# A change to a kernel

A Trainium2 kernel in raw Bass. Each change is traced through the code before it is run; then its result is given, and at the end why.

## The inputs

From the reference program:

~~~python
kernel_name = 'mk_gnn_resnorm_d2_gnn_r8_3e3e88'
~~~

The reference program's inputs, by name, type and shape:

~~~text
x: float32 [6250, 256]
src: int32 [200000]
dst: int32 [200000]
edge_attr_64: float32 [200000, 64]
edge_weight: float32 [200000]
L0_gnn_W_edge: float32 [64, 64]
L0_gnn_W_n2m: float32 [128, 256]
L0_gnn_Wq: float32 [128, 128]
L0_gnn_bq: float32 [128]
L0_gnn_Wk: float32 [128, 128]
L0_gnn_bk: float32 [128]
L0_gnn_Wv: float32 [128, 128]
L0_gnn_bv: float32 [128]
L0_gnn_We: float32 [128, 64]
L0_gnn_Wskip: float32 [128, 128]
L0_gnn_bskip: float32 [128]
L0_gnn_Wbeta: float32 [1, 384]
L0_gnn_W_m2n: float32 [256, 128]
L1_gnn_wq: float32 [256, 256]
L1_gnn_bq: float32 [256]
L1_gnn_wk: float32 [256, 256]
L1_gnn_bk: float32 [256]
L1_gnn_wv: float32 [256, 256]
L1_gnn_bv: float32 [256]
L1_gnn_ws: float32 [256, 256]
L1_gnn_bs: float32 [256]
L1_gnn_we: float32 [1, 1]
L1_gnn_be: float32 [1]
L1_gnn_g1: float32 [256]
L1_gnn_b1: float32 [256]
L1_gnn_g2: float32 [256]
L1_gnn_b2: float32 [256]
L1_gnn_w_ff1: float32 [256, 512]
L1_gnn_b_ff1: float32 [512]
L1_gnn_w_ff2: float32 [512, 256]
L1_gnn_b_ff2: float32 [256]
~~~

## The kernel

This version passes the check below. Parts that the changes do not touch are left out, as marked.

~~~python
from contextlib import ExitStack
import numpy as np
import concourse.bass as bass
from concourse import mybir
F32, BF16, I32 = mybir.dt.float32, mybir.dt.bfloat16, mybir.dt.int32
ALU = mybir.AluOpType
ACT = mybir.ActivationFunctionType
ENGINE = mybir.EngineType
AX = mybir.AxisListType
P = 128
N, E, D = 6250, 200000, 256
DM, DR, HEADS = 128, 64, 4
OUTC = DM // HEADS
NW = -(-N // P)
NP = NW * P
JT = 4
SUPER = JT * P
NS = -(-E // SUPER)
# ... lines 19 to 21 left out
NC = -(-(NS + NW - 1) // CH)
NPAIR = NC * CH
SG = -(-NS // P)
# ... lines 25 to 27 left out
OHS = 4
LEAD = 5
SUMMED = (((), (), (0,), (1, 2), (3,), (4, 5), (6,), (7,)),
          ((), (), (0,), (1,), (2, 3), (4,), (5, 6), (7,)))
ONE_HOTS = ((), (), (2, 3), (4,), (5, 6), (7,), (), ())
SLOTS = 2 * CH
# ... lines 34 to 39 stand in the diff
        eng.wait_ge(sem, value)
def stand_by(eng, gate, sem, value):
    if isinstance(value, int):
        after(eng, sem, value)
    else:
        eng.wait_ge(sem, value)
        eng.sem_inc(gate, 1)
def build(nc, a, out):
    ctx = ExitStack()
    with ctx:
        def sb(name, shape, dt=F32):
            return ctx.enter_context(nc.sbuf_tensor(name, shape, dt))
        def sem(name):
            return ctx.enter_context(nc.semaphore(name))
# ... lines 54 to 56 left out
        q0_d = dram("q0_d", (NW, P, DM))
        xr_d = dram("xr_d", (NW, P, DM))
# ... lines 59 to 63 left out
        ident = sb("ident", [P, P])
        iota_row = sb("iota_row", [P, P])
        iota_col = sb("iota_col", [P, 1])
        ones = sb("ones", [P, P])
        tri = sb("tri", [P, P])
# ... lines 69 to 73 left out
        w_n2m = sb("w_n2m", [P, 2, DM])
        w_qkvs = sb("w_qkvs", [P, 4 * DM])
        b_qkvs = sb("b_qkvs", [P, 4 * DM])
        w_edge = sb("w_edge", [DR, DR])
        w_et = sb("w_et", [DR, DM])
        w_c = sb("w_c", [P, DM])
        w_beta = sb("w_beta", [P, 3, DM])
        w_gate = sb("w_gate", [P, 2, DM])
# ... lines 82 to 93 left out
        sched = sb("sched", [P, SG, 3], I32)
        sched_w = sb("sched_w", [P, SG, 3], I32)
        sched_f = sb("sched_f", [P, SG, 3])
        n_win = sb("n_win", [P, SG])
        d_win = sb("d_win", [P, SG])
        start = sb("start", [P, SG])
        base_tab = sb("base_tab", [P, NPAIR])
        node_tab = sb("node_tab", [P, NPAIR])
        keep_tab = sb("keep_tab", [P, NPAIR])
        pair_tab = sb("pair_tab", [1, NPAIR, 4], I32)
        land_tab = sb("land_tab", [1, NPAIR, 2], I32)
        slot_tab = sb("slot_tab", [1, NPAIR], I32)
        start_tab = sb("start_tab", [1, SG * P], I32)
        src_all = sb("src_all", [P, NS * JT], I32)
        last_pair = sb("last_pair", [P, 4])
        last_int = sb("last_int", [1, P], I32)
        ps = ctx.enter_context(nc.psum_tensor("ps", [P, 8, 512], F32))
# ... lines 111 to 113 left out
        pair_no, t_of, w_of = [dst_row[b][:, 0:NPAIR].bitcast(F32) for b in range(3)]
        row_i, slot_i, even_i = (dst_row[3][0:1, 0:NPAIR], ea[0][0:1, 0:NPAIR].bitcast(I32),
                                 ea[1][0:1, 0:NPAIR].bitcast(I32))
        fresh, rest = ea[2][:, 0:NPAIR], ea[3][:, 0:NPAIR]
# ... lines 118 to 126 left out
        begun = oh_space[:, 0:SG * NPAIR].rearrange("p (g n) -> p g n", g=SG)
# ... lines 128 to 141 left out
        full = sb("full", [P, P])
# ... lines 143 to 159 left out
        msg_space = sb("msg", [P, OHS * JT * (DM + HEADS)])
        msg = [msg_space[:, b * JT * (DM + HEADS):(b + 1) * JT * (DM + HEADS)].rearrange("p (j n) -> p j n", j=JT)
               for b in range(OHS)]
        stepped = msg_space[:, 0:SG * NPAIR].rearrange("p (g n) -> p g n", g=SG)
# ... lines 164 to 166 left out
        def slot_buffers(*shape):
            bufs = []
            for b in range(U):
# ... lines 170 to 172 left out
                bufs.append(buf.rearrange("p (k n) -> p k n", n=shape[1]) if len(shape) == 2 else buf)
            return bufs
        def norm_buffers():
            return [slot_buffers(n) for n in (6, 2, 1, 1)]
        nrow, nacc, nsum, nres = slot_buffers(D), slot_buffers(D + 1), slot_buffers(D + 1), slot_buffers(D + 1)
        nT, nT2, nden = slot_buffers(4, P), slot_buffers(4, P), slot_buffers(HEADS)
        shared = list(used)
# ... lines 180 to 190 stand in the diff
        s_cst = sem("constants_and_windows_ready")
        s_start = sem("starts_ready")
        s_begun = sem("begun_and_last_ready")
        s_pairs = sem("pairs_and_last_ready")
        s_tab = sem("tables_ready")
        s_wcp, s_wc = sem("edge_weight_product"), sem("edge_weight_ready")
        s_phase = sem("phase_done")
        phases = [0]
        def end_phase(eng, n):
            eng.drain().then_inc(s_phase, 1)
            eng.wait_ge(s_phase, 5 * n)
        def held(ap, slot):
            return ap[:, bass.ds(slot, 1), :, :].rearrange("p o j n -> p (o j) n")
        def load_row(engine, ap, low=None, top=None, because=None):
# ... lines 205 to 209 left out
        def window(ap, w):
            return ap[bass.ds(w, 1)].rearrange("o p c -> (o p) c")
        def node_rows(ap, w):
            return ap[bass.ds(w * P, P), :]
        def slots(name):
            return [sem(f"{name}{b}") for b in range(U)]
        n0 = dict(load=slots("n0_loaded"), store=slots("n0_stored"), m=sem("n0_m"), mT=sem("n0_mT"),
                  big=sem("n0_projected"), kv=sem("n0_biased"))
        loaded = slots("n_loaded")
        n1 = dict(load=loaded, store=slots("n1_stored"), z=sem("n1_gate_sum"), en=sem("n1_gate_exp"),
                  mix=sem("n1_mixed"), tp=sem("n1_mixedT"), tc=sem("n1_mixedT_copied"), y=sem("n1_out"),
                  x1=sem("n1_x1"), xt=sem("n1_x1T"), xc=sem("n1_x1T_copied"),
                  q=sem("n1_qT"), qc=sem("n1_qT_copied"), qk=sem("n1_qk"), high=sem("n1_high"), low=sem("n1_low"), split=sem("n1_split"))
        def turns(b):
            return -(-(NW - b) // U)
        def loaded2(b, k):
            return 48 * (turns(b) + k)
        n2 = dict(load=loaded, store=slots("n2_stored"), mean=sem("n2_attention"), tp=sem("n2_T"),
# ... lines 228 to 231 left out
        roots2 = [(sem(f"n2_var{r}"), sem(f"n2_rstd{r}")) + tuple(bufs) for r, bufs in enumerate((norm_att, norm_ffn, norm_end))]
        def edge_sems(n):
# ... lines 234 to 236 left out
            s = {x: sem(f"l{n}_{x}") for x in names if n == 0 or x not in ("e", "added")}
            for x in ("gathered", "stored"):
                s[x] = [sem(f"l{n}_{x}{b}") for b in range(2)]
            return s
        s_l = [edge_sems(0), edge_sems(1)]
        for x in ("ld_row", "ld_q", "ld_ea"):
            s_l[0][x] = s_l[1][x] = [sem(f"{x}{b}") for b in range(PLACES)]
        s_kept = sem("sources_loaded_indices_kept")
        s_idx = [sem(f"ld_idx{st}") for st in range(CH)]
# ... lines 246 to 248 left out
        L0, L1 = Layer(), Layer()
        L0.s, L0.H, L0.D, L0.table, L0.q_d, L0.acc_d, L0.AW = s_l[0], HEADS, DM, kv_d, q0_d, acc0_d, DM + HEADS
        L1.s, L1.H, L1.D, L1.table, L1.q_d, L1.acc_d, L1.AW = s_l[1], 1, D, x1_d, q1_d, acc1_d, D + 1
        L0.oht, L0.qw = [b[:, 0:SUPER] for b in place], [b[:, SUPER:SUPER + DM] for b in place]
        L1.oht = [b[:, 0:HB].bitcast(BF16) for b in place]
        L1.qw = [b[:, HB:HB + 3 * (D + 1) // 2 + 1].bitcast(BF16)[:, 0:3 * (D + 1)] for b in place]
        L0.rows, L1.rows = kv_rows, x1_rows
        L0.summed, L1.summed = SUMMED
        L0.idx_before, L1.idx_before = 0, 16 * NC
        L0.loads_before, L1.loads_before = 0, 16 * NPAIR // PLACES
        L0.idx_sem, L1.idx_sem = s_idx, [s_idx[0]] * CH
        for L in (L0, L1):
            L.R = NI * L.H
        def chunks(eng, emit):
            emit(0, 0, True, False)
            for c in range(1, NC):
                emit(c, c % 2, True, True)
            emit(NC, NC % 2, False, True)
        def loads_done(L, c, st):
# ... lines 268 to 286 stand in the diff
                return ps[:, 2 * b, :]
            return ps[:, 2 * b:2 * b + 2, :].rearrange("p k n -> p (k n)")
        def e_ps(b):
            return ps[:, 2 * b + 1, :]
        def agg_ps(L, b):
            return ps[:, 4 + b, 0:L.AW]
        turn_ps = ps[:, 6, :]
        arr_ps, back_ps, so_ps = ps[:, 7, 0:P], ps[:, 7, P:P + 2 * NI], ps[:, 6, 3 * P:3 * P + HEADS]
# ... lines 295 to 329 stand in the diff
                def free_idx(c):
                    wait(s["masked"], c - 1)
                def load_idx(c, par, steps):
                    for st in steps:
                        wait(s_idx[st], 16 * c)
                        t = sp.value_load(pair_tab[0:1, CH * c + st, 0:1])
                        sp.dma_start(idx[par][:, st, :], a["idx"][bass.ds(t, 1)].rearrange("o p c -> (o p) c"))\
                          .then_inc(s_idx[st], 16)
                def keep_idx(c, par):
                    for st in range(CH):
                        wait(s_idx[st], 16 * (c + 1))
                    sp.dma_start(window(idx_d, c), idx[par][:, :, :].rearrange("p s j -> p (s j)")).then_inc(s_kept, 16)
                def load_idx_chunk(c, par):
                    wait(s_idx[0], L.idx_before + 16 * c)
                    sp.dma_start(idx[par][:, :, :].rearrange("p s j -> p (s j)"), window(idx_d, c)).then_inc(s_idx[0], 16)
# ... lines 345 to 370 left out
                def emit(c, par, scores, sums):
# ... lines 372 to 381 left out
                    for st in range(CH):
# ... lines 383 to 385 left out
                        if st == (1 if L is L0 else 2) and not last:
                            free_idx(c + 1)
                            if L is L0:
                                wait(s_kept, 16 * (c + 1))
# ... lines 390 to 396 left out
                for b in range(2):
                    sp.wait_ge(s["stored"][b], 16 * NPAIR // 2)
                sp.wait_ge(s_kept, 16 * (NC + 1))
            edge_loads(L0)
            end_phase(sp, 2)
            def n1_load(w, b, k):
                wait(n1["x1"], w - U + 1)
                sp.dma_start(nacc[b][:, 0:L0.AW], window(acc0_d, sp.value_load(last_int[0:1, bass.ds(w, 1)]))).then_inc(n1["load"][b], 16)
                sp.dma_start(nxr[b][:, :], window(xr_d, w)).then_inc(n1["load"][b], 16)
                sp.dma_start(nrow[b][:, :], node_rows(a["x"], w)).then_inc(n1["load"][b], 16)
            def n1_store_x1(w, b, k):
                wait(n1["x1"], w + 1)
                sp.dma_start(node_rows(x1_d, w), nres[b][:, 0:D]).then_inc(n1["store"][b], 16)
            def n1_store_q(w, b, k):
                wait(n1["split"], w + 1)
                sp.dma_start(window(q1_d, w).rearrange("p (k n) -> p k n", k=3), nq[b][:, :, :])\
# ... lines 413 to 419 stand in the diff
            def n2_load(w, b, k):
                wait(n2["tp"], w - U + 1)
                wait(n2["skip"], w - U + 1)
                wait(n2["load"][b], loaded2(b, k))
                sp.dma_start(nacc[b][:, :], window(acc1_d, sp.value_load(last_int[0:1, bass.ds(w, 1)]))).then_inc(n2["load"][b], 16)
                sp.dma_start(nrow[b][:, :], node_rows(x1_d, w)).then_inc(n2["load"][b], 16)
            def n2_load_again(w, b, k):
                wait(roots2[2][0], w - U + 1)
                wait(n2["load"][b], loaded2(b, k) + 32)
                sp.dma_start(nagain[b][:, :], node_rows(x1_d, w)).then_inc(n2["load"][b], 16)
            def n2_store(w, b, k):
                wait(n2["res"], w + 1)
                sp.dma_start(node_rows(out, w), nres[b][:, 0:D]).then_inc(n2["store"][b], 16)
            pipeline(sp, (n2_load, -2), (n2_load_again, 1), (n2_store, 6))
            for b in range(U):
                sp.wait_ge(n2["store"][b], 16 * turns(b))
        @block.gpsimd
        def _(pool):
# ... lines 438 to 440 left out
            pool.drain().then_inc(s_iota, 1)
# ... lines 442 to 470 left out
            for h in (HEADS, 1):
                pool.affine_select(out=sel_j[h][:, :], in_=sel_j[h][:, :], compare_op=ALU.is_ge, fill=0.0, base=h - 1,
                                   pattern=[[h, NI]], channel_multiplier=-1)
# ... lines 474 to 480 stand in the diff
                s = L.s
                summed = s["msg" if L is L0 else "agg"]
                starts = {}
                for t in range(NS):
# ... lines 485 to 491 stand in the diff
                    after(pool, s["gathered"][t % 2], 64 * (t // 2))
                    for j in range(JT):
                        pool.indirect_dma_start(
                            out=L.rows[:, t % SLOTS, j, 0:D], out_offset=None, in_=L.table,
                            in_offset=bass.IndirectOffsetOnAxis(ap=src_all[:, t * JT + j:t * JT + j + 1], axis=0))\
# ... lines 497 to 505 left out
            def n1_split(w, b, k):
# ... lines 507 to 509 left out
                pool.tensor_tensor(nq[b][:, 2, :], nlow[b][:, :], nq[b][:, 1, :], ALU.subtract).then_inc(n1["split"], 1)
# ... lines 511 to 516 left out
            def n2_skip(w, b, k):
                pool.wait_ge(n2["load"][b], loaded2(b, k) + 32)
                after(pool, roots2[0][0], w - U + 1)
                pool.tensor_tensor(nskip[b][:, :], nrow[b][:, :], rows1[:, BS, :], ALU.add).then_inc(n2["skip"], 1)
            def n2_x2_bias(w, b, k):
                pool.wait_ge(n2["x2"], w + 1)
                after(pool, roots2[1][0], w - U + 1)
                pool.tensor_tensor(nup[b][:, :], nx2[b][:, :], rows1[:, BF2, :], ALU.add).then_inc(n2["up"], 1)
            def n2_x1_bias(w, b, k):
                pool.wait_ge(n2["load"][b], loaded2(b, k + 1))
                pool.tensor_tensor(nagain[b][:, :], nagain[b][:, :], rows1[:, B2, :], ALU.add).then_inc(n2["end"], 1)
            pipeline(pool, (n2_skip, -1), (n2_x1_bias, 4), (n2_x2_bias, 2), (root(roots2[1]), 4), (root(roots2[0]), 1),
# ... lines 529 to 549 stand in the diff
                def spread_nodes(c, st):
                    c, st = c + st // CH, st % CH
                    g = CH * c + st
# ... lines 553 to 571 left out
                def messages(c, par, st):
                    wait(s["agg"], CH * c + st - OHS + 1)
                    act.activation(msg[st % OHS][:, :, :].rearrange("p j (h c) -> p j h c", h=HEADS)[:, :, :, OUTC],
                                   prob[par][:, st * JT:(st + 1) * JT, :], ACT.Copy).then_inc(s["msgp"], 1)
                def store(c, st):
# ... lines 577 to 579 left out
                    act.dma_start(window(L.acc_d, g), acc[st % ACCS][:, 0:L.AW]).then_inc(s["stored"][b], 16)
# ... lines 581 to 664 left out
            def n1_high(w, b, k):
                wait(n1["qk"], w + 1)
                act.activation(nq[b][:, 0, :], ps[:, 2 * b, 0:D + 1], ACT.Copy, scale=D ** -0.5).then_inc(n1["high"], 1)
# ... lines 668 to 685 left out
            pipeline(act, (n2_T, 0), (n2_gelu, 3), (n2_x2T, 2))
        @block.vector
        def _(v):
            v.wait_ge(s_iota, 1)
            v.tensor_scalar(ident[:, :], iota_row[:, :], iota_col[:, 0:1], None, ALU.is_equal)
# ... lines 691 to 777 stand in the diff
                slot = {}
                def first_node(c, par):
                    v.wait_ge(s["ld_row"][0], loads_done(L, c, 0))
                    v.tensor_tensor(rel_first[par][0:H, :], dst_row[0][0:H, 0:1], base_tab[0:H, bass.ds(CH * c, 1)],
                                    ALU.subtract).then_inc(s["first"], 1)
                def add_edges(c, par, st):
                    b = st % 2
                    kv = held(kv_rows, slot[CH * c + st]).rearrange("p j (m n) -> p j m n", m=2)
                    v.wait_ge(s["landed"], CH * c + st + 1)
                    v.wait_ge(s["e"], CH * c + st + 1)
                    v.tensor_tensor(kv, kv, e_ps(b).rearrange("p (j n) -> p j n", j=JT).unsqueeze(2)
                                    .to_broadcast([P, JT, 2, DM]), ALU.add).then_inc(s["added"], 1)
# ... lines 790 to 809 left out
                def mask(c, par):
                    for st in range(CH if L is L0 else 1):
                        v.wait_ge(L.idx_sem[st], L.idx_before + 16 * (c + 1))
                    dst = idx[par][:, :, 0:JT]
# ... lines 814 to 843 left out
                def scan_tiles(c, par):
# ... lines 845 to 850 left out
                    ends = (fwd[0:R, P - 1:P], bwd[0:R, 0:1], pen_r[0:R, 0:1], carry_r[0:R, 0:1])
# ... lines 852 to 882 left out
                def subtract(c, par):
# ... lines 884 to 1001 left out
            def n1_mean(w, b, k):
                v.wait_ge(n1["load"][b], 48 * (k + 1))
# ... lines 1004 to 1017 left out
            def n1_mix(w, b, k):
# ... lines 1019 to 1023 left out
                v.scalar_tensor_tensor(mixed[b], more_x[b], nz[b][:, 5:6], mean[b], ALU.mult, ALU.add)\
                 .then_inc(n1["mix"], 1)
            def n1_residual(w, b, k):
                v.wait_ge(n1["y"], w + 1)
# ... lines 1028 to 1034 stand in the diff
                v.wait_ge(n1["high"], w + 1)
                after(v, n1["split"], w - U + 1)
                v.scalar_tensor_tensor(nlow[b][:, :], ps[:, 2 * b, 0:D + 1], D ** -0.5, nq[b][:, 0, :],
                                       ALU.mult, ALU.subtract).then_inc(n1["low"], 1)
                yield
            pipeline(v, [(n1_norm, 3), (n1_mix, 1), (n1_mean, 0), (n1_residual, 2), (n1_low, 4)])
# ... lines 1041 to 1043 left out
            def n2_weights(w, b, k):
                v.wait_ge(n2["load"][b], loaded2(b, k) + 32)
# ... lines 1046 to 1048 left out
            def n2_mean(w, b, k):
                v.tensor_scalar(nsum[b][:, :], nacc[b][:, :], nden[b][:, 1:2], None, ALU.mult).then_inc(n2["mean"], 1)
# ... lines 1051 to 1070 left out
            def n2_norm2(w, b, k):
# ... lines 1072 to 1076 left out
                v.scalar_tensor_tensor(nend[b][:, :], nffn[b][:, :], rstd[b][:, 0:1], nagain[b][:, :], ALU.mult, ALU.add)
                yield from moments(nend[b][:, :], b, roots2[2])
            def n2_norm3(w, b, k):
                after(v, n2["store"][b], 16 * k)
                normal(nres[b][:, 0:D], nend[b][:, :], w, b, roots2[2]).then_inc(n2["res"], 1)
                yield
# ... lines 1083 to 1121 stand in the diff
                slot = {}
                def edge_keys(c, st):
                    c, st = c + st // CH, st % CH
                    g, b = CH * c + st, st % 2
                    if L is L0:
                        after(pe, s["added"], g - 1)
# ... lines 1128 to 1146 left out
                def bias_products(par, st):
                    if L is L1:
                        for j in range(JT):
                            n = st * JT + j
                            i = mm(qb_ps[par][:, 3 * n:3 * (n + 1)], L.oht[st % PLACES][:, j * P:(j + 1) * P],
                                   L.qw[st % PLACES][:, D::D + 1])
# ... lines 1153 to 1176 stand in the diff
                    pe.wait_ge(s["msg"], g + 1)
                    pe.wait_ge(s["msgp"], g + 1)
                    after(pe, s["acc"], g - 1)
                    summed = msg[st % OHS] if L is L0 else held(x1_rows, slot.pop(g))
                    for j in range(JT):
                        i = mm(agg_ps(L, b), oh[:, st % OHS, j, :], summed[:, j, :], j == 0, j == JT - 1)
# ... lines 1183 to 1260 left out
            def n2_T(w, b, k):
                pe.wait_ge(n2["mean"], w + 1)
                for m in range(4):
                    part = nsum[b] if m < 2 else nrow[b]
# ... lines 1265 to 1276 left out
            def n2_up(w, b, k):
                pe.wait_ge(n2["xc"], w + 1)
                for f in range(4):
                    for m in range(2):
                        i = mm(ps[:, 2 * b + 1, f * P:(f + 1) * P], w_f1[:, m, f * P:(f + 1) * P], nT[b][:, m, :],
                               m == 0, m == 1)
                i.then_inc(n2["u"], 1)
            def n2_down(w, b, k):
                pe.wait_ge(n2["g"], w + 1)
                for m in range(4):
# ... lines 1287 to 1293 stand in the diff
    def arr(v):
        return np.asarray(v)
    def halves(m):
        m = arr(m)
        return m.reshape(-1, P, m.shape[1]).transpose(1, 0, 2)
    x, src, dst = arr(x), arr(src), arr(dst)
# ... lines 1300 to 1308 left out
    before = np.full(EP, -1, dst.dtype)
# ... lines 1310 to 1312 left out
    sched = np.zeros((SG * P, 3), dst.dtype)
# ... lines 1314 to 1319 left out
    sched = sched.reshape(SG, P, 3).transpose(1, 0, 2)
    k1t = np.concatenate([arr(w["L1_gnn_wk"]).T, arr(w["L1_gnn_bk"])[:, None]], axis=1)
    arrays = {
        "xT": xp.T.reshape(2, P, NP).transpose(1, 0, 2), "x": xp, "idx": idx, "src": tiles(padded(src, 0)).transpose(1, 0, 2).reshape(P, NS * JT), "dst_row": dstp.reshape(NS, SUPER),
# ... lines 1324 to 1344 left out
~~~

## The check

Each version is built for the chip and then run in the instruction-level simulator with its race detector on. The run must end, and the outputs must be finite and agree with the reference within bounds. A version can fail by a data race, a semaphore race, a deadlock, NaN or inf, wrong values, a read of memory that it has not written, or a refusal by the build. The simulator fills memory that was never written with NaN and refuses most reads of bytes that still belong to an earlier tile. The race detector takes semaphore waits and drains, with what follows from them, as order. Queue order serves between TensorE's matmuls and transposes, except in the row-tile case below; on another engine it does not order a compute instruction's write after an earlier compute instruction's read, whatever the distance. It also counts as data races, when nothing orders them, two engines on one PSUM bank and 32-partition quadrant, reads included; two matmuls from different row tiles of one tiling mode into one bank and quadrant; and two Pool instructions in which different Q7 cores both read or both write the same 16 partitions, the cores being counted from each operand's start partition. A wait on an engine's compute instruction covers its earlier compute instructions. Most reads of SBUF or PSUM bytes last written under another tensor's name are refused, padding included.

## Change 1, to the kernel above

~~~diff
--- before.py
+++ after.py
@@ -34,6 +34,7 @@
 NO_NODE = 1 << 20
 BY_DVE = 2
 U = 4
+AT_COUNTS, AT_STARTS, AT_PAIRS, AT_LAST = 6, 14, 26, 38
 EPS = 1e-5
 def after(eng, sem, value):
     if not (isinstance(value, int) and value <= 0):
@@ -180,11 +181,16 @@
         nx, nh, nbig, nxr, nlow, nz = (slot_buffers(2, P), slot_buffers(D), slot_buffers(4 * DM), slot_buffers(DM),
                                        slot_buffers(D + 1), slot_buffers(8))
         norm_x1 = norm_buffers()
+        LB = 3
+        late = [msg_space[:, b * 640:(b + 1) * 640] for b in range(LB)]
+        lx = [t[:, 0:2 * P].rearrange("p (k n) -> p k n", n=P) for t in late]
+        lT, lq, lxr = [[t[:, k * P:(k + 1) * P] for t in late] for k in (2, 3, 4)]
         nq = [msg_space[:, b * 512:b * 512 + 512].bitcast(BF16)[:, 0:3 * (D + 1)].rearrange("p (k n) -> p k n", k=3) for b in range(U)]
         used[:] = shared
         nskip, natt, nx2, nup, nffn, nagain, nend = [slot_buffers(D) for _ in range(7)]
         norm_att, norm_ffn, norm_end = norm_buffers(), norm_buffers(), norm_buffers()
         s_w = sem("weights_loaded")
+        s_w0 = sem("first_weights_loaded")
         s_sched = sem("sched_loaded")
         s_iota = sem("iotas_ready")
         s_zst = sem("zeros_stored")
@@ -268,19 +274,27 @@
             return L.loads_before + 16 * (CH // PLACES * c + st // PLACES + 1)
         def more(c, st):
             return not (isinstance(c, int) and CH * c + st >= NPAIR)
-        def pipeline(eng, *items):
+        def late_turns(b):
+            return -(-(NW - b) // LB)
+        def late_loads(b, k):
+            return 16 * (turns(b) + k + 1)
+        def stored1(b, k):
+            return 32 * ((late_turns(b) if b < LB else 0) + k)
+        def pipeline(eng, *items, between=(), bufs=U):
             def step(n):
+                for part in between[n] if n in between else ():
+                    part()
                 for item in items:
                     at = []
                     for stage, lag in item if isinstance(item, list) else [item]:
                         if 0 <= n - lag < NW:
-                            k, b = divmod(n - lag, U)
+                            k, b = divmod(n - lag, bufs)
                             at.append(stage(n - lag, b, k))
                     while isinstance(item, list) and at:
                         at = [stage for stage in at if next(stage, "ended") != "ended"]
                         eng.drain()
             lags = [lag for item in items for stage, lag in (item if isinstance(item, list) else [item])]
-            for n in range(min(0, *lags), NW + max(lags)):
+            for n in range(min([0] + lags), NW + max(lags)):
                 step(n)
         def q_ps(L, b):
             if L.H == HEADS:
@@ -295,35 +309,45 @@
         qb_ps = [ps[:, 7, 208 + 3 * NI * b:208 + 3 * NI * (b + 1)] for b in range(2)]
         @block.sync
         def _(sp):
-            gate = sem("sp_gate")
             def wait(s, value):
-                stand_by(sp, gate, s, value)
-            sp.dma_start(sched[:, :, :], a["sched"]).then_inc(s_sched, 16)
+                after(sp, s, value)
+            first_loads = [
+                (w_n2m[:, :, :], a["w_n2m"]), (w_qkvs[:, :], a["w_qkvs"]),
+                (b_qkvs[:, :], a["b_qkvs"].partition_broadcast(P)),
+            ]
+            for dst, src in first_loads:
+                sp.dma_start(dst, src).then_inc(s_w0, 16)
+            assert len(first_loads) == N_FIRST
             loads = [
-                (w_n2m[:, :, :], a["w_n2m"]), (w_qkvs[:, :], a["w_qkvs"]), (w_edge[:, :], a["w_edge"]),
+                (w_edge[:, :], a["w_edge"]),
                 (w_et[:, :], a["w_et"]), (w_m2n[:, :], a["w_m2n"]), (w_q1[:, :, :], a["w_q1"]), (b_q1[:, :], a["b_q1"]),
                 (w_k1t[:, :, :], a["w_k1t"]), (w_v1[:, :, :], a["w_v1"]), (w_s1[:, :, :], a["w_s1"]),
                 (w_f1[:, :, :], a["w_f1"]), (b_f1[:, :], a["b_f1"]), (w_f2[:, :, :], a["w_f2"]),
-                (b_qkvs[:, :], a["b_qkvs"].partition_broadcast(P)),
                 (w_beta[:, :, :].rearrange("p k n -> p (k n)"), a["w_beta"].partition_broadcast(P)),
                 (rows1[:, :, :].rearrange("p k n -> p (k n)"), a["rows1"].partition_broadcast(P)),
                 (we_be[:, :], a["we_be"].partition_broadcast(P)),
             ]
-            for dst, src in loads:
-                sp.dma_start(dst, src).then_inc(s_w, 16)
-            assert len(loads) == N_WEIGHTS
-            sp.dma_start(src_all[:, :], a["src"]).then_inc(s_kept, 16)
+            def other_loads():
+                sp.dma_start(sched[:, :, :], a["sched"]).then_inc(s_sched, 16)
+                sp.dma_start(src_all[:, :], a["src"]).then_inc(s_kept, 16)
+                for dst, src in loads:
+                    sp.dma_start(dst, src).then_inc(s_w, 16)
+                assert len(loads) == N_WEIGHTS
             def n0_load(w, b, k):
                 wait(n0["m"], w - U + 1)
                 sp.dma_start(nx[b][:, :, :], a["xT"][:, :, bass.ds(w * P, P)]).then_inc(n0["load"][b], 16)
-            def n0_store_q(w, b, k):
-                wait(n0["kv"], w + 1)
-                sp.dma_start(window(q0_d, w), nbig[b][:, 0:DM]).then_inc(n0["store"][b], 16)
-            pipeline(sp, (n0_load, -3), (n0_store_q, 1))
-            for b in range(U):
-                sp.wait_ge(n0["store"][b], 48 * turns(b))
+            pipeline(sp, (n0_load, -3), between={1: [other_loads]})
+            sp.wait_ge(s_tab, 1)
+            def late_load(w, b, k):
+                wait(n0["m"], NW + w - LB + 1 if w >= LB else 0)
+                sp.dma_start(lx[b], a["xT"][:, :, bass.ds(w * P, P)]).then_inc(n0["load"][b], 16)
+            def late_store(w, b, k):
+                wait(n0["kv"], NW + w + 1)
+                sp.dma_start(window(q0_d, w), lq[b]).then_inc(n1["store"][b], 16)
+            pipeline(sp, (late_load, -2), (late_store, 1), bufs=LB)
+            for b in range(LB):
+                sp.wait_ge(n1["store"][b], 32 * late_turns(b))
             sp.wait_ge(s_zst, 32)
-            sp.wait_ge(s_tab, 1)
             end_phase(sp, 1)
             def edge_loads(L):
                 s = L.s
@@ -413,7 +437,7 @@
                   .then_inc(n1["store"][b], 16)
             pipeline(sp, (n1_load, -1), (n1_store_x1, 3), (n1_store_q, 4))
             for b in range(U):
-                sp.wait_ge(n1["store"][b], 32 * turns(b))
+                sp.wait_ge(n1["store"][b], stored1(b, turns(b)))
             end_phase(sp, 3)
             edge_loads(L1)
             end_phase(sp, 4)
@@ -474,7 +498,10 @@
             pool.drain().then_inc(s_iota, 1)
             pool.dma_start(acc0_d[NPAIR], zero_rows[:, 0:L0.AW]).then_inc(s_zst, 16)
             pool.dma_start(acc1_d[NPAIR], zero_rows[:, 0:L1.AW]).then_inc(s_zst, 16)
-            end_phase(pool, 1)
+            pool.drain().then_inc(s_phase, 1)
+            for b in range(U):
+                pool.wait_ge(n0["store"][b], 16 * turns(b))
+            pool.wait_ge(s_tab, 1)
             pool.wait_ge(s_kept, 16)
             gate = sem("pool_gate")
             def gathers(L):
@@ -485,7 +512,7 @@
                     if t % 8 == LEAD - 1:
                         k = t - LEAD + 1
                         starts.update(zip(range(k, k + 8), load_row(ENGINE.Pool, start_tab[0:1, k:k + 8], 0, NPAIR)))
-                    if t >= LEAD:
+                    if t >= (SLOTS if L is L0 else LEAD):
                         stand_by(pool, gate, s["score"], starts[t - LEAD + 1])
                     if t >= SLOTS:
                         stand_by(pool, gate, summed, starts.pop(t - SLOTS + 1))
@@ -529,21 +556,28 @@
                      (root(roots2[2]), 5))
         @block.scalar
         def _(act):
-            gate = sem("act_gate")
             def wait(s, value):
-                stand_by(act, gate, s, value)
-            act.wait_ge(s_iota, 2)
-            act.wait_ge(s_wcp, 1)
-            act.activation(w_c[0:DR, :], ps[0:DR, 7, 0:DM], ACT.Copy).then_inc(s_wc, 1)
+                after(act, s, value)
+            def edge_weight():
+                act.wait_ge(s_iota, 2)
+                act.wait_ge(s_wcp, 1)
+                act.activation(w_c[0:DR, :], ps[0:DR, 7, 0:DM], ACT.Copy).then_inc(s_wc, 1)
             def n0_messagesT(w, b, k):
                 wait(n0["m"], w + 1)
                 wait(n0["big"], w - U + 1)
-                act.activation(nT[b][:, 0, :], ps[:, 2 * b, 0:P], ACT.Copy).then_inc(n0["mT"], 1)
+                act.activation(nT[b][:, 0, :], ps[:, b, 0:P], ACT.Copy).then_inc(n0["mT"], 1)
             def n0_store_kv(w, b, k):
                 wait(n0["kv"], w + 1)
                 act.dma_start(node_rows(kv_d, w), nres[b][:, 0:2 * DM]).then_inc(n0["store"][b], 16)
-                act.dma_start(window(xr_d, w), nxr[b][:, :]).then_inc(n0["store"][b], 16)
-            pipeline(act, (n0_messagesT, 0), (n0_store_kv, 1))
+            pipeline(act, (n0_messagesT, 0), (n0_store_kv, 2), between={AT_LAST: [edge_weight]})
+            def late_messagesT(w, b, k):
+                wait(n0["m"], NW + w + 1)
+                wait(n0["big"], NW + w - LB + 1)
+                act.activation(lT[b], ps[:, b, 0:P], ACT.Copy).then_inc(n0["mT"], 1)
+            def late_store_xr(w, b, k):
+                wait(n0["kv"], NW + w + 1)
+                act.dma_start(window(xr_d, w), lxr[b]).then_inc(n1["store"][b], 16)
+            pipeline(act, (late_messagesT, 0), (late_store_xr, 2), bufs=LB)
             end_phase(act, 1)
             def edge(L):
                 s = L.s
@@ -691,87 +725,97 @@
             v.tensor_scalar(tri[:, :], iota_row[:, :], iota_col[:, 0:1], None, ALU.is_gt)
             v.memset(ones[:, :], 1.0)
             v.drain().then_inc(s_cst, 1)
-            v.wait_ge(s_sched, 16)
-            v.tensor_scalar(sched_w[:, :, :], sched[:, :, :], 7, None, ALU.arith_shift_right)
-            v.drain()
-            v.tensor_copy(sched_f[:, :, :], sched_w[:, :, :])
-            v.drain()
-            v.tensor_tensor(n_win[:, :], sched_f[:, :, 1], sched_f[:, :, 0], ALU.subtract)
-            v.tensor_tensor(d_win[:, :], sched_f[:, :, 0], sched_f[:, :, 2], ALU.subtract)
-            v.drain()
-            v.tensor_scalar(n_win[:, :], n_win[:, :], 1.0, None, ALU.add)
-            v.tensor_scalar(d_win[:, :], d_win[:, :], -1.0, None, ALU.add)
-            v.drain().then_inc(s_cst, 1)
-            v.wait_ge(s_start, 1)
-            v.tensor_copy(start[:, :], ps[:, 0, 0:SG])
-            v.drain()
-            for gcol in range(SG):
-                v.tensor_scalar(begun[:, gcol, :], pair_no[:, :], start[:, gcol:gcol + 1], None, ALU.is_ge)
-                v.tensor_scalar(stepped[:, gcol, :], pair_no[:, :], start[:, gcol:gcol + 1], d_win[:, gcol:gcol + 1],
-                                ALU.is_ge, ALU.mult)
-            v.drain().then_inc(s_begun, 1)
-            v.wait_ge(s_pairs, 1)
-            v.tensor_scalar(t_of[:, :], ps[:, 1, 0:NPAIR], -1.0, float(NS - 1), ALU.add, ALU.min)
-            v.tensor_tensor(w_of[:, :], pair_no[:, :], ps[:, 2, 0:NPAIR], ALU.add)
-            v.drain()
-            v.tensor_scalar(w_of[:, :], w_of[:, :], float(NW), None, ALU.min)
-            v.drain()
-            v.tensor_copy(start_tab[0:1, :], ps[0:1, 4, 0:SG * P])
-            v.tensor_scalar(base_tab[:, :], w_of[:, :], float(P), None, ALU.mult)
-            v.tensor_scalar(node_tab[:, :], w_of[:, :], float(P), iota_col[:, 0:1], ALU.mult, ALU.add)
-            v.memset(keep_tab[:, 0:1], 0.0)
-            v.tensor_tensor(keep_tab[:, 1:NPAIR], w_of[:, 1:NPAIR], w_of[:, 0:NPAIR - 1], ALU.is_equal)
-            v.tensor_scalar(begun[:, 0, :], w_of[:, :], iota_col[:, 0:1], None, ALU.is_le)
-            v.tensor_scalar(begun[:, 1, :], w_of[:, :], iota_col[:, 0:1], None, ALU.is_equal)
-            v.drain()
-            v.tensor_reduce(last_pair[:, 0:2], begun[:, 0:2, :], AX.X, ALU.add)
-            v.drain()
-            v.tensor_scalar(last_pair[:, 2:3], last_pair[:, 0:1], float(-1 - NPAIR), None, ALU.add)
-            v.tensor_scalar(last_pair[:, 1:2], last_pair[:, 1:2], 1.0, None, ALU.min)
-            v.drain()
-            v.tensor_tensor(last_pair[:, 3:4], last_pair[:, 2:3], last_pair[:, 1:2], ALU.mult)
-            v.drain()
-            v.tensor_scalar(last_pair[:, 0:1], last_pair[:, 3:4], float(NPAIR), None, ALU.add)
-            v.drain().then_inc(s_begun, 1)
-            v.wait_ge(s_pairs, 2)
-            v.tensor_copy(last_int[:, :], ps[0:1, 3, 0:P])
-            v.drain().then_inc(s_tab, 1)
-            v.wait_ge(s_iota, 2)
-            t0, new = t_of[0:1, :], fresh[0:1, :]
-            v.tensor_copy(pair_tab[0:1, :, 0], t0)
-            v.tensor_scalar(pair_tab[0:1, :, 1], w_of[0:1, :], float(NW - 1), None, ALU.min)
-            v.memset(fresh[0:1, 0:1], 0.0)
-            v.tensor_tensor(fresh[0:1, 1:NPAIR], t_of[0:1, 1:NPAIR], t_of[0:1, 0:NPAIR - 1], ALU.is_equal)
-            v.tensor_scalar(rest[0:1, :], t0, -1.0, float(NS), ALU.mult, ALU.add)
-            v.tensor_copy(row_i, t0)
-            v.drain()
-            v.tensor_tensor(new, new, rest[0:1, :], ALU.mult)
-            v.tensor_scalar(slot_i, row_i, SLOTS - 1, None, ALU.bitwise_and)
-            v.tensor_scalar(even_i, row_i, 1, None, ALU.arith_shift_right)
-            v.drain()
-            v.tensor_tensor(pair_tab[0:1, :, 2], t0, new, ALU.add)
-            v.tensor_copy(slot_tab[0:1, :], slot_i)
-            v.tensor_scalar(land_tab[0:1, :, 0], even_i, 64.0, 64.0, ALU.mult, ALU.add)
-            v.tensor_scalar(row_i, row_i, 1.0, None, ALU.add)
-            v.drain()
-            v.tensor_scalar(row_i, row_i, 1, None, ALU.arith_shift_right)
-            v.drain()
-            v.tensor_scalar(land_tab[0:1, :, 1], row_i, 64.0, 64.0, ALU.mult, ALU.max)
-            v.drain()
-            v.wait_ge(s_w, 16 * N_WEIGHTS)
-            v.tensor_tensor(w_gate[:, 0, :], w_beta[:, 0, :], w_beta[:, 2, :], ALU.add)
-            v.tensor_tensor(w_gate[:, 1, :], w_beta[:, 1, :], w_beta[:, 2, :], ALU.subtract)
+            def window_counts():
+                v.wait_ge(s_sched, 16)
+                v.tensor_scalar(sched_w[:, :, :], sched[:, :, :], 7, None, ALU.arith_shift_right)
+                v.drain()
+                v.tensor_copy(sched_f[:, :, :], sched_w[:, :, :])
+                v.drain()
+                v.tensor_tensor(n_win[:, :], sched_f[:, :, 1], sched_f[:, :, 0], ALU.subtract)
+                v.tensor_tensor(d_win[:, :], sched_f[:, :, 0], sched_f[:, :, 2], ALU.subtract)
+                v.drain()
+                v.tensor_scalar(n_win[:, :], n_win[:, :], 1.0, None, ALU.add)
+                v.tensor_scalar(d_win[:, :], d_win[:, :], -1.0, None, ALU.add)
+                v.drain().then_inc(s_cst, 1)
+            def starts_of_steps():
+                v.wait_ge(s_start, 1)
+                v.tensor_copy(start[:, :], ps[:, 7, P:P + SG])
+                v.drain()
+                for gcol in range(SG):
+                    v.tensor_scalar(begun[:, gcol, :], pair_no[:, :], start[:, gcol:gcol + 1], None, ALU.is_ge)
+                    v.tensor_scalar(stepped[:, gcol, :], pair_no[:, :], start[:, gcol:gcol + 1], d_win[:, gcol:gcol + 1],
+                                    ALU.is_ge, ALU.mult)
+                v.drain().then_inc(s_begun, 1)
+            def pairs_of_steps():
+                v.wait_ge(s_pairs, 1)
+                v.tensor_scalar(t_of[:, :], ps[:, 5, 0:NPAIR], -1.0, float(NS - 1), ALU.add, ALU.min)
+                v.tensor_tensor(w_of[:, :], pair_no[:, :], ps[:, 6, 0:NPAIR], ALU.add)
+                v.drain()
+                v.tensor_scalar(w_of[:, :], w_of[:, :], float(NW), None, ALU.min)
+                v.drain()
+                v.tensor_copy(start_tab[0:1, :], ps[0:1, 4, 0:SG * P])
+                v.tensor_scalar(base_tab[:, :], w_of[:, :], float(P), None, ALU.mult)
+                v.tensor_scalar(node_tab[:, :], w_of[:, :], float(P), iota_col[:, 0:1], ALU.mult, ALU.add)
+                v.memset(keep_tab[:, 0:1], 0.0)
+                v.tensor_tensor(keep_tab[:, 1:NPAIR], w_of[:, 1:NPAIR], w_of[:, 0:NPAIR - 1], ALU.is_equal)
+                v.tensor_scalar(begun[:, 0, :], w_of[:, :], iota_col[:, 0:1], None, ALU.is_le)
+                v.tensor_scalar(begun[:, 1, :], w_of[:, :], iota_col[:, 0:1], None, ALU.is_equal)
+                v.drain()
+                v.tensor_reduce(last_pair[:, 0:2], begun[:, 0:2, :], AX.X, ALU.add)
+                v.drain()
+                v.tensor_scalar(last_pair[:, 2:3], last_pair[:, 0:1], float(-1 - NPAIR), None, ALU.add)
+                v.tensor_scalar(last_pair[:, 1:2], last_pair[:, 1:2], 1.0, None, ALU.min)
+                v.drain()
+                v.tensor_tensor(last_pair[:, 3:4], last_pair[:, 2:3], last_pair[:, 1:2], ALU.mult)
+                v.drain()
+                v.tensor_scalar(last_pair[:, 0:1], last_pair[:, 3:4], float(NPAIR), None, ALU.add)
+                v.drain().then_inc(s_begun, 1)
+            def last_pairs():
+                v.wait_ge(s_pairs, 2)
+                v.tensor_copy(last_int[:, :], ps[0:1, 7, 2 * P:3 * P])
+                v.wait_ge(s_iota, 2)
+                t0, new = t_of[0:1, :], fresh[0:1, :]
+                v.tensor_copy(pair_tab[0:1, :, 0], t0)
+                v.tensor_scalar(pair_tab[0:1, :, 1], w_of[0:1, :], float(NW - 1), None, ALU.min)
+                v.memset(fresh[0:1, 0:1], 0.0)
+                v.tensor_tensor(fresh[0:1, 1:NPAIR], t_of[0:1, 1:NPAIR], t_of[0:1, 0:NPAIR - 1], ALU.is_equal)
+                v.tensor_scalar(rest[0:1, :], t0, -1.0, float(NS), ALU.mult, ALU.add)
+                v.tensor_copy(row_i, t0)
+                v.drain()
+                v.tensor_tensor(new, new, rest[0:1, :], ALU.mult)
+                v.tensor_scalar(slot_i, row_i, SLOTS - 1, None, ALU.bitwise_and)
+                v.tensor_scalar(even_i, row_i, 1, None, ALU.arith_shift_right)
+                v.drain()
+                v.tensor_tensor(pair_tab[0:1, :, 2], t0, new, ALU.add)
+                v.tensor_copy(slot_tab[0:1, :], slot_i)
+                v.tensor_scalar(land_tab[0:1, :, 0], even_i, 64.0, 64.0, ALU.mult, ALU.add)
+                v.tensor_scalar(row_i, row_i, 1.0, None, ALU.add)
+                v.drain()
+                v.tensor_scalar(row_i, row_i, 1, None, ALU.arith_shift_right)
+                v.drain()
+                v.tensor_scalar(land_tab[0:1, :, 1], row_i, 64.0, 64.0, ALU.mult, ALU.max)
+                v.drain().then_inc(s_tab, 1)
+            def gate_weights():
+                v.wait_ge(s_w, 16 * N_WEIGHTS)
+                v.tensor_tensor(w_gate[:, 0, :], w_beta[:, 0, :], w_beta[:, 2, :], ALU.add)
+                v.tensor_tensor(w_gate[:, 1, :], w_beta[:, 1, :], w_beta[:, 2, :], ALU.subtract)
+            v.wait_ge(s_w0, 16 * N_FIRST)
             v.tensor_scalar(b_qkvs[:, 0:DM], b_qkvs[:, 0:DM], OUTC ** -0.5, None, ALU.mult)
             v.drain()
             def n0_bias(w, b, k):
                 v.wait_ge(n0["big"], w + 1)
-                after(v, n0["store"][b], 48 * k)
-                proj = ps[:, 2 * b + 1, :]
-                v.scalar_tensor_tensor(nbig[b][:, 0:DM], proj[:, 0:DM], OUTC ** -0.5, b_qkvs[:, 0:DM], ALU.mult, ALU.add)
-                v.tensor_tensor(nres[b][:, 0:2 * DM], proj[:, DM:3 * DM], b_qkvs[:, DM:3 * DM], ALU.add)
-                v.tensor_tensor(nxr[b][:, :], proj[:, 3 * DM:4 * DM], b_qkvs[:, 3 * DM:4 * DM], ALU.add)\
+                after(v, n0["store"][b], 16 * k)
+                v.tensor_tensor(nres[b][:, 0:2 * DM], ps[:, b, P:P + 2 * DM], b_qkvs[:, DM:3 * DM], ALU.add)\
                  .then_inc(n0["kv"], 1)
-            pipeline(v, (n0_bias, 1))
+            pipeline(v, (n0_bias, 1), between={AT_COUNTS: [window_counts], AT_STARTS: [starts_of_steps], AT_PAIRS: [pairs_of_steps],
+                                               AT_LAST: [last_pairs, gate_weights]})
+            def late_bias(w, b, k):
+                v.wait_ge(n0["big"], NW + w + 1)
+                after(v, n1["store"][b], 32 * k)
+                proj = ps[:, b, P:P + 2 * DM]
+                v.scalar_tensor_tensor(lq[b], proj[:, 0:DM], OUTC ** -0.5, b_qkvs[:, 0:DM], ALU.mult, ALU.add)
+                v.tensor_tensor(lxr[b], proj[:, DM:2 * DM], b_qkvs[:, 3 * DM:4 * DM], ALU.add).then_inc(n0["kv"], 1)
+            pipeline(v, (late_bias, 1), bufs=LB)
             end_phase(v, 1)
             def edge(L):
                 s, H, R = L.s, L.H, L.R
@@ -1028,7 +1072,7 @@
                 v.tensor_tensor(nh[b][:, :], nrow[b][:, :], ps[:, 2 * b + 1, 0:D], ALU.add)
                 yield from moments(nh[b][:, :], b, roots1[0])
             def n1_norm(w, b, k):
-                after(v, n1["store"][b], 32 * k)
+                after(v, n1["store"][b], stored1(b, k) if k else 0)
                 normal(nres[b][:, 0:D], nh[b][:, :], w, b, roots1[0]).then_inc(n1["x1"], 1)
                 yield
             def n1_low(w, b, k):
@@ -1083,39 +1127,55 @@
             pipeline(v, [(n2_forward, 4), (n2_mean, 0), (n2_norm1, 2), (n2_norm2, 5), (n2_norm3, 6), (n2_weights, -1), (n2_attended, 1)])
         @block.tensor
         def _(pe):
-            gate = sem("pe_gate")
             def mm(out_, lhsT, rhs, first=True, last=True):
                 return pe.matmul(out_, lhsT=lhsT, rhs=rhs, start=first, stop=last)
-            pe.wait_ge(s_cst, 2)
-            for gcol in range(SG):
-                for m in range(gcol + 1):
-                    i = mm(ps[:, 0, gcol:gcol + 1], tri[:, :] if m == gcol else ones[:, :], n_win[:, m:m + 1],
-                           m == 0, m == gcol)
-            i.then_inc(s_start, 1)
-            pe.wait_ge(s_begun, 1)
-            for gcol in range(SG):
-                mm(ps[0:1, 4, gcol * P:(gcol + 1) * P], start[:, gcol:gcol + 1], ident[:, :])
-            for bank, part in ((1, begun), (2, stepped)):
+            def window_counts():
+                pe.wait_ge(s_cst, 2)
                 for gcol in range(SG):
-                    i = mm(ps[:, bank, 0:NPAIR], ones[:, :], part[:, gcol, :], gcol == 0, gcol == SG - 1)
-            i.then_inc(s_pairs, 1)
-            pe.wait_ge(s_w, 16 * N_WEIGHTS)
-            mm(ps[0:DR, 7, 0:DM], w_edge[:, :], w_et[:, :]).then_inc(s_wcp, 1)
-            pe.wait_ge(s_begun, 2)
-            mm(ps[0:1, 3, 0:P], last_pair[:, 0:1], ident[:, :]).then_inc(s_pairs, 1)
-            pe.wait_ge(s_tab, 1)
-            pe.wait_ge(s_wc, 1)
+                    for m in range(gcol + 1):
+                        i = mm(ps[:, 7, P + gcol:P + gcol + 1], tri[:, :] if m == gcol else ones[:, :], n_win[:, m:m + 1],
+                               m == 0, m == gcol)
+                i.then_inc(s_start, 1)
+            def pairs_of_steps():
+                pe.wait_ge(s_begun, 1)
+                for gcol in range(SG):
+                    mm(ps[0:1, 4, gcol * P:(gcol + 1) * P], start[:, gcol:gcol + 1], ident[:, :])
+                for bank, part in ((5, begun), (6, stepped)):
+                    for gcol in range(SG):
+                        i = mm(ps[:, bank, 0:NPAIR], ones[:, :], part[:, gcol, :], gcol == 0, gcol == SG - 1)
+                i.then_inc(s_pairs, 1)
+            def last_pairs():
+                pe.wait_ge(s_w, 16 * N_WEIGHTS)
+                mm(ps[0:DR, 7, 0:DM], w_edge[:, :], w_et[:, :]).then_inc(s_wcp, 1)
+                pe.wait_ge(s_begun, 2)
+                mm(ps[0:1, 7, 2 * P:3 * P], last_pair[:, 0:1], ident[:, :]).then_inc(s_pairs, 1)
             def n0_messages(w, b, k):
                 pe.wait_ge(n0["load"][b], 16 * (k + 1))
-                after(pe, n0["mT"], w - U + 1)
+                after(pe, n0["kv"], w - U + 1)
                 for m in range(2):
-                    i = mm(ps[:, 2 * b, 0:P], w_n2m[:, m, :], nx[b][:, m, :], m == 0, m == 1)
+                    i = mm(ps[:, b, 0:P], w_n2m[:, m, :], nx[b][:, m, :], m == 0, m == 1)
                 i.then_inc(n0["m"], 1)
             def n0_project(w, b, k):
                 pe.wait_ge(n0["mT"], w + 1)
-                after(pe, n0["kv"], w - U + 1)
-                mm(ps[:, 2 * b + 1, :], nT[b][:, 0, :], w_qkvs[:, :]).then_inc(n0["big"], 1)
-            pipeline(pe, (n0_messages, 0), (n0_project, 1))
+                mm(ps[:, b, P:P + 2 * DM], nT[b][:, 0, :], w_qkvs[:, DM:3 * DM]).then_inc(n0["big"], 1)
+            pe.wait_ge(s_w0, 16 * N_FIRST)
+            pipeline(pe, (n0_messages, 0), (n0_project, 1),
+                     between={AT_COUNTS + 2: [window_counts], AT_PAIRS - 2: [pairs_of_steps], AT_LAST: [last_pairs]})
+            pe.wait_ge(s_tab, 1)
+            pe.wait_ge(s_wc, 1)
+            def late_messages(w, b, k):
+                pe.wait_ge(n0["load"][b], late_loads(b, k))
+                after(pe, n0["kv"], NW + w - LB + 1)
+                for m in range(2):
+                    i = mm(ps[:, b, 0:P], w_n2m[:, m, :], lx[b][:, m, :], m == 0, m == 1)
+                i.then_inc(n0["m"], 1)
+            def late_project(w, b, k):
+                pe.wait_ge(n0["mT"], NW + w + 1)
+                for m in (0, 3):
+                    at = P + m % 2 * DM
+                    i = mm(ps[:, b, at:at + DM], lT[b], w_qkvs[:, m * DM:(m + 1) * DM])
+                i.then_inc(n0["big"], 1)
+            pipeline(pe, (late_messages, 0), (late_project, 1), bufs=LB)
             end_phase(pe, 1)
             def edge(L):
                 s, H, R = L.s, L.H, L.R
@@ -1153,24 +1213,24 @@
                         if st != 1:
                             i.then_inc(s["q"], 1)
                 def turn(c):
-                    stand_by(pe, gate, s["masked"], c + 1)
+                    after(pe, s["masked"], c + 1)
                     sc = biased[:, :, 0:H].rearrange("p n h -> p (n h)") if H == HEADS else biased[:, :, 0]
                     pn = pen[:, :, 0:H].rearrange("p n h -> p (n h)") if H == HEADS else pen[:, :, 0]
                     pe.transpose(turn_ps[0:R, 0:P], sc, ident[:, :])
                     pe.transpose(turn_ps[0:R, P:2 * P], pn, ident[:, :]).then_inc(s["turned"], 1)
                 def arrange(c):
-                    stand_by(pe, gate, s["ends"], c + 1)
+                    after(pe, s["ends"], c + 1)
                     mm(arr_ps[0:H, :], sel_h[H][0:R, :], spread[0:R, :, :].rearrange("p m n -> p (m n)"))\
                         .then_inc(s["arranged"], 1)
                 def carry_back(c):
-                    stand_by(pe, gate, s["carries"], c + 1)
+                    after(pe, s["carries"], c + 1)
                     mm(back_ps[0:R, :], sel_ht[H][0:H, 0:R], carry[0:H, :, :].rearrange("p m n -> p (m n)"))\
                         .then_inc(s["spreadback"], 1)
                 def turn_back(c):
-                    stand_by(pe, gate, s["full"], c + 1)
+                    after(pe, s["full"], c + 1)
                     pe.transpose(turn_ps[:, 2 * P:2 * P + R], full[0:R, :], ident[0:R, 0:R]).then_inc(s["fullT"], 1)
                 def shrink_first(c):
-                    stand_by(pe, gate, s["so_in"], c + 1)
+                    after(pe, s["so_in"], c + 1)
                     mm(so_ps[:, 0:H], first_oh[0:H, :], shrink_d[0:H, 0:H]).then_inc(s["so"], 1)
                 def back(c, par, st):
                     g, b = CH * c + st, st % 2
@@ -1287,7 +1347,8 @@
                     i = mm(ps[:, 2 * b, 0:D], nT2[b][:, m, :], w_f2[:, m, :], m == 0, m == 3)
                 i.then_inc(n2["f"], 1)
             pipeline(pe, (n2_T, 0), (n2_up, 3), (n2_lin, 0), (n2_down, 3), (n2_x2T, 2))
-N_WEIGHTS = 17
+N_WEIGHTS = 14
+N_FIRST = 3
 def kernel(x, src, dst, edge_attr_64, edge_weight, **w):
     import concourse.bacc as bacc
     from concourse.bass_utils import run_bass_kernel_spmd
~~~

### Trace

1. Hunks in order.
- Step constants 6, 14, 26 and 38 are added.
- `late` buffers are cut from `msg_space` (3 × 640 columns), and a new semaphore `s_w0` is added.
- `pipeline` gains `between` and `bufs`.
- Sync: loads are split into first and other; n0 loads are followed by a late pass (`late_load`, `late_store`) on `n0["load"]` and `n1["store"]`.
- The n1 store counts become `stored1`.
- Pool: it no longer waits for phase 1 but for `n0["store"]`, `s_tab` and `s_kept`. The L0 score gate starts at SLOTS.
- Scalar: `edge_weight` moves to step 38; late copies and xr stores are added.
- Vector: the table code moves into steps 6, 14, 26 and 38, and PSUM reads move to banks 5, 6 and 7. `n0_bias` handles only k and v; `late_bias` is new.
- Tensor: table matmuls move to banks 7, 5 and 6, and those in bank 4 stay; n0 uses one bank per slot (0 to 3); late matmuls use banks 0 to 2. The gates become plain waits.
- N_WEIGHTS is 14, N_FIRST 3.

2. Sizes. NW = 49, NS = 391, SG = 4. SUMMED has 8 entries per layer, which fits CH = 8; then NPAIR = 440 and SLOTS = 16. `msg_space` has 4·4·132 = 2112 columns; `late` ends at 1920 and `stepped` at 1760. The new `loads` list has 14 entries (12 plus the removed bias and two projections would be the old 17 less 3), so the assertions hold.

3. Does `late` overwrite `stepped` while it is read? The bank 6 matmuls read `stepped`, then raise `s_pairs`; Vector waits for that and later drains into `s_tab`. Sync runs `sp.wait_ge(s_tab, 1)` before `late_load`. That chain closes it.

4. Do the interleaved waits form a cycle? Tensor step 8 waits `s_cst` 2, whose second increment is in Vector step 6, after bias 4. Vector step 14 waits `s_start` from Tensor step 8. Tensor step 24 waits `s_begun` 1 from Vector step 14. Vector step 26 waits `s_pairs` 1 from Tensor step 24. At step 38 Tensor waits `s_begun` 2 from Vector step 26, and Scalar waits `s_wcp` from Tensor step 38. Each provider comes earlier, so no cycle appears.

5. n0 banks. Tensor writes `ps[:, b, 0:P]` after `kv` reaches w − 3, so bias w − 4 has left the bank. Scalar then reads columns 0:128, and the projection waits `mT` ≥ w + 1. Vector reads 128:384 after `big`. In steady state every pair is ordered: a slot is in one engine's hands at a time.

6. Table banks at steps 8 to 26. Bank 7 columns 128:132 are written before `s_start` and read by Vector in step 14. Tensor's next write there is in step 38, after `s_begun` 2. Banks 4, 5 and 6 are written in Tensor step 24 and read after `s_pairs` 1. These close.

7. Bank 7 at step 38. Tensor issues
`mm(ps[0:DR, 7, 0:DM], w_edge[:, :], w_et[:, :]).then_inc(s_wcp, 1)`, then `pe.wait_ge(s_begun, 2)`, then
`mm(ps[0:1, 7, 2 * P:3 * P], last_pair[:, 0:1], ident[:, :]).then_inc(s_pairs, 1)`.
Scalar's `edge_weight` waits `s_wcp` 1 and reads `ps[0:DR, 7, 0:DM]`, partitions 0 to 63, before raising `s_wc`. Is Tensor's second write held until that read ends? `s_begun` 2 comes from Vector step 26 and says nothing about Scalar. `pe.wait_ge(s_wc, 1)` stands only after the whole n0 pipeline, so it comes too late. The two accesses are on bank 7, quadrant 0 (partition 0 is in both), though in disjoint columns. The Trainium skill (PSUM page) states that two engines on one bank and 32-partition quadrant collide whatever the columns. In the removed code the second product went to bank 3; its move to bank 7 creates the pair.

8. Could another wait close it by accident? Scalar's read needs `s_iota` 2 and `s_wcp`. Tensor between the two matmuls waits for nothing of Scalar's. Scalar's earlier `mT` increments, up to w = 37, come before `edge_weight` in its stream and prove nothing about it. The pair is unordered on every schedule.

9. The same place on Vector: `v.wait_ge(s_pairs, 2)` then `v.tensor_copy(last_int[:, :], ps[0:1, 7, 2 * P:3 * P])`. No wait links this read to Scalar's `s_wc` either, so Scalar and Vector may read bank 7, quadrant 0 together. The check counts reads too. A second conflict in the same step.

10. The handover to the late pass, bank 0. n0 window 48 has b = 0, and Vector reads bank 0 in bias 48, making `kv` 49. `late_messages(0)` waits `after(pe, n0["kv"], NW + w - LB + 1)`, 49 − 3 + 1 = 47: only bias 46. Tensor may therefore write bank 0 while bias 48 reads it. Late window 1 waits for 48, and bank 1's last user is window 45, so it is covered. Another data race, later in the run.

11. The handover on `n0["load"][0]`. n0 load 48 (k = 12) takes the count to 208, and `late_load(0)` raises the same semaphore with no wait on `m`, since `if w >= LB else 0` skips it. `s_tab` was raised near step 38 and load 48 is issued only after `m` ≥ 45, so both DMAs can be in flight. Tensor's wait for 208 can then be met by a mixture. The Trainium skill (DMA page) warns of two in-flight DMAs sharing a semaphore. A semaphore race, met after step 38.

12. The rest. `stored1` counts 32 per late turn of slots 0 to 2 and zero for slot 3; late windows number 17, 16 and 16, which agrees with the waits. Pool starts gathers after every kv store, so the kv table is complete. Where `slot_buffers` lives is left out, so its overlap with the tables or gathered rows is not judged. The L0 gate starting at t = 16 still waits for `starts[12]`, which was filled earlier.

13. Weighing. The faults in steps 7 and 9 are certain under order analysis and come at pipeline step 38. The semaphore race of step 11 and the bank 0 race of step 10 follow at the end of the first pass. The forecast is a data race first, on PSUM bank 7 between Tensor's `last_pair` product and Scalar's copy into `w_c`.

Verdict before the run: it fails with a data race (chance of passing: 4 in 100).

### Result

The version failed with a data race.

~~~text
PsumBankConflict: PSUM bank conflict (core 0): Activation READ(ps) and the earlier DVE READ(ps) both use PSUM bank 7, partitions 0-31, and nothing orders them: the earlier instruction is DVE instruction #72 and engine Activation is only synchronized with DVE instructions through #70.
Prior Instruction I-79932 : DVE TensorCopy wait:S[pairs_and_last_ready]>=2 out=[dt.int32@last_int_set:[[128, 1], [1, 128]]] in=[dt.float32@ps_set+3840:[[4096, 1], [1, 128]]] 
Current Instruction I-64856 : ACT Activation wait:S[edge_weight_product]>=1 out=[dt.float32@w_c_set:[[128, 64], [1, 128]]] in=[dt.float32@ps_set+3584:[[4096, 64], [1, 128]], 0, 1, 0] func=ActivationFunctionType.Copy  update:S[edge_weight_ready]++1
~~~

## Trying a fix

Step 9 found this: DVE #72, the `last_int` copy, and Activation's `w_c` copy share bank 7, partitions 0-31; Activation knows DVE through #70. Bank 5 cures it and step 7, since `s_begun` 2 follows its last reader. Steps 10 and 11 need floors of NW.

~~~diff
--- before.py
+++ after.py
@@ -340,5 +340,5 @@
             sp.wait_ge(s_tab, 1)
             def late_load(w, b, k):
-                wait(n0["m"], NW + w - LB + 1 if w >= LB else 0)
+                wait(n0["m"], NW + max(w - LB + 1, 0))
                 sp.dma_start(lx[b], a["xT"][:, :, bass.ds(w * P, P)]).then_inc(n0["load"][b], 16)
             def late_store(w, b, k):
@@ -773,5 +773,5 @@
             def last_pairs():
                 v.wait_ge(s_pairs, 2)
-                v.tensor_copy(last_int[:, :], ps[0:1, 7, 2 * P:3 * P])
+                v.tensor_copy(last_int[:, :], ps[0:1, 5, 2 * P:3 * P])
                 v.wait_ge(s_iota, 2)
                 t0, new = t_of[0:1, :], fresh[0:1, :]
@@ -1149,5 +1149,5 @@
                 mm(ps[0:DR, 7, 0:DM], w_edge[:, :], w_et[:, :]).then_inc(s_wcp, 1)
                 pe.wait_ge(s_begun, 2)
-                mm(ps[0:1, 7, 2 * P:3 * P], last_pair[:, 0:1], ident[:, :]).then_inc(s_pairs, 1)
+                mm(ps[0:1, 5, 2 * P:3 * P], last_pair[:, 0:1], ident[:, :]).then_inc(s_pairs, 1)
             def n0_messages(w, b, k):
                 pe.wait_ge(n0["load"][b], 16 * (k + 1))
@@ -1166,5 +1166,5 @@
             def late_messages(w, b, k):
                 pe.wait_ge(n0["load"][b], late_loads(b, k))
-                after(pe, n0["kv"], NW + w - LB + 1)
+                after(pe, n0["kv"], NW + max(w - LB + 1, 0))
                 for m in range(2):
                     i = mm(ps[:, b, 0:P], w_n2m[:, m, :], lx[b][:, m, :], m == 0, m == 1)
~~~

Scalar becomes the only reader of bank 7 at step 38. Late loads follow all 49 `m` increments, so Tensor has already taken its load counts; the first late matmul follows bias 48. None of these providers waits on the late pass, so no cycle appears. The remaining risk is in parts left out: where `slot_buffers` overlaps the tables or the early gathers. Chance of passing: 72 in 100.

The patched version passed the check.

The check passes, and the patch cures the fault: `last_pair`'s product and its read share bank 5, whose earlier read precedes `s_begun` 2. No run tested the two floors alone, and the patched version was not run on a chip. "floors of NW" are needed only for slot 0: `m` 46 and 47 would do for late loads 1 and 2, and `kv` 48 already covered late window 1. Slot 0 comes first in both queues, so its wait already holds the later slots back and their floors add no order.

## Why change 1 failed

The deciding rule is the check's, and the PSUM page of the Trainium skill agrees: two engines conflict on one bank and 32-partition quadrant, reads included, even at disjoint columns. Before the change the `last_pair` product stood in bank 3, apart from Scalar's read of bank 7. The change put it in bank 7, and no wait orders Vector's read of it against Scalar's read there. On a chip. harm would come where the two reads overlap: that page measures ScalarE and VectorE reads colliding, with an error and mostly wrong data.

The trace in hindsight. The verdict of a data race was right. Step 9 decided it, naming the reported pair.

Step 13 is false in forecasting the first report "between Tensor's `last_pair` product and Scalar's copy": the report is on two reads, Vector's and Scalar's. Step 7's pair is unordered too by the printed waits, but no run shows it reported. Step 6 is false that Tensor's next write in bank 7 comes after `s_begun` 2: the `w_edge` product stands before that wait, and `s_begun` 1, awaited in Tensor step 24, orders it after Vector's read of `start`. Step 2's "12 plus the removed bias and two projections" is miscounted: 14 + 3 = 17. Its CH = 8 was inferred, since that line is left out.

The faults of steps 10 and 11 were never reported by a run. Step 11 names slot 0 alone, but slots 1 and 2 are open too: Sync has awaited only `m` 45, while the messages of windows 45 and 46 raise it to 46 and 47. The patched version has none of these, since both waits are at least NW = 49.

To carry over. When a scratch result moves to another PSUM bank, list every engine that reads or writes that bank and quadrant, reads against reads included, and find the wait that orders each pair even where the columns are disjoint.
